# A change to a kernel

A Trainium2 kernel in Tile for eight cores. Each change is traced through the code before it is run; then its result is given, and at the end why.

## The inputs

From the reference program:

~~~python
kernel_name = 'mk_prb_d1_jaxref_r8_9901a1'
~~~

The reference program's inputs, by name, type and shape, before any split over the cores:

~~~text
L0_attn_x: bfloat16 [2, 512, 256]
L0_attn_Wq: bfloat16 [256, 256]
L0_attn_Wk: bfloat16 [256, 64]
L0_attn_Wv: bfloat16 [256, 64]
L0_attn_Wo: bfloat16 [256, 256]
L0_ffn_SU_ug: bfloat16 [256]
L0_ffn_SU_dp: bfloat16 [1024]
L0_ffn_Wscale_ug: bfloat16 [2048]
L0_ffn_Wscale_dp: bfloat16 [256]
L0_ffn_W_up: bfloat16 [1024, 256]
L0_ffn_W_gate: bfloat16 [1024, 256]
L0_ffn_W_down: bfloat16 [256, 1024]
~~~

## The kernel

This version passes the check below.

~~~python
from contextlib import ExitStack
import numpy as np
import ml_dtypes
from concourse import bass, mybir
from concourse.libnrt import PhysicalAddress, get_dma_mask_from_physical, logical_to_physical_core_id
BF = mybir.dt.bfloat16
F32 = mybir.dt.float32
ALU = mybir.AluOpType
ACTF = mybir.ActivationFunctionType
AX = mybir.AxisListType
GROUPS = [list(range(8))]
def input_shard_spec():
    g = ("core_b", "hbm")
    return {
        "L0_attn_x": ("core_a", None, None),
        "L0_ffn_W_up": (g, None),
        "L0_ffn_W_gate": (g, None),
        "L0_ffn_SU_dp": (g,),
    }
def _const_tables():
    bf = ml_dtypes.bfloat16
    p = np.arange(128)
    ident = np.eye(128, dtype=np.float32)
    had = np.array([[(-1.0) ** bin(a & b).count("1") for b in p] for a in p], dtype=np.float32)
    sel = np.zeros((128, 4, 32), np.float32)
    for q in p:
        sel[q, :, q % 32] = 1.0
    aug = np.zeros((128, 8), np.float32)
    aug[:, 0] = p % 32 == 16
    common = np.concatenate([ident, aug, had, -had, sel.reshape(128, 128)], axis=1).astype(bf)
    own = np.zeros((4, 128, 640), np.float32)
    h4 = np.array([[(-1.0) ** bin(a & b).count("1") for b in range(4)] for a in range(4)])
    for i in range(4):
        key = (4 * np.arange(32)[None, :] + np.arange(4)[:, None]).reshape(-1)
        tok = 4 * (p % 32) + i
        own[i, :, 0:128] = np.where(key[None, :] > tok[:, None], -1e30, 0.0)
        for a in range(4):
            own[i, :, 128 + 128 * a:256 + 128 * a] = h4[i, a] * ident
    return common, own.astype(bf)
ORDER = """
xe1:A xe0:D wtr0:P svT:D xq0:D we0:D xq1:D K0:P K1:P diag0:D Q0:P Q1:P we1:A fold1:P qT3:D kT:A diag1:D suh:G
A3:P qTr:D m3_1:D svb:P m3_0:D svT2:A A20_2:P wF1:A fold0:P wF0:A dT0:P p3lo:P dT1:P m20_3:D dTe:A m20_2:D
g1:P g0:P q3lo:D A20_0:P B3_0:P sgh:G th1:A m3_2:D m3_3:D sc1:G sc2:G th0:A h1_1:D e3_1:A e3_0:A u1:P us1:A
V:P m20_0:D p20hi:P u0:P us0:A gwm:P m20_1:D vaug:A q20hi:D h1_0:D p20lo:P q20lo:D p3hi:P gwe:A B20_2:P
e20_3:A A1_2:P q3hi:D e20_2:A B20_0:P h_0:D m1_2:D h_1:D B3_2:P e3_2:A A1_0:P e20_0:A dn0:P m1_3:D m1_1:D
dn1:P e3_3:A m1_0:D p1:P q1:D pe0:A pv20_0:P pv20_3:P pv20_2:P B1:P e20_1:A e1_2:A pv3_0:P pv3_3:P pe1:D
pv3_1:P pv3_2:P pv20_1:P e1_0:A f20a:D pv1_2:P pv1_0:P e1_1:A send:G e1_3:A pv1_1:P f3a:D pv1_3:P f1a:D
f20b:P f3b:P f20c:D FX:P f1b:P f3c:D f1c:D FR:P FW:P fin:D
"""
BANKS = """
a1_0:2 a1_1:6 a1_2:6 a1_3:1 a20_0:2 a20_1:0 a20_2:1 a20_3:7 a3_0:0 a3_1:4 a3_2:3 a3_3:5 b1_0:2 b1_1:7 b1_2:6
b1_3:1 b20_0:5 b20_1:3 b20_2:0 b20_3:2 b3_0:7 b3_1:4 b3_2:4 b3_3:7 dp:2 fp0:6 fp1:2 gp:7 kp:0 n1:2 n20hi:4
n20lo:5 n3hi:4 n3lo:0 op:1 pg0:1 pg1:6 po0:0 po1:4 pu0:3 pu1:5 pv1:6 pv20:5 pv3:0 qp:1 svp:3 svp2:6 tp1:6
tp20:5 tp3:0 tw0:4 tw1:2 tx0:0 tx1:1 vp:6
"""
NWARM = 9
def _mask(src, dst, n, skip=0):
    free = get_dma_mask_from_physical(src, dst)
    es = [e for e in range(16) if free >> e & 1]
    return es
def kernel(tc, ins, outs):
    nc = tc.nc
    out = outs[0]
    common_np, own_np = _const_tables()
    common_d = nc.inline_tensor(common_np, name="ctab")
    own_d = nc.inline_tensor(own_np, name="otab")
    ET = mybir.EngineType
    x_d = ins["L0_attn_x"]
    with (
        tc.sbuf_pool(name="const", bufs=1) as cp,
        tc.sbuf_pool(name="work", bufs=1) as wp,
        tc.sbuf_pool(name="rot", bufs=3) as rp,
        ExitStack() as stack,
        tc.manual_schedule(),
    ):
        order = [e.split(":") for e in ORDER.split()]
        bank_of = {k: int(v) for k, v in (e.split(":") for e in BANKS.split())}
        pools = [stack.enter_context(tc.psum_pool(name=f"pb{b}", bufs=1)) for b in range(8)]
        tiles = {}
        def T(name, dt=F32):
            if name not in tiles:
                b = bank_of[name]
                tiles[name] = pools[b].tile([128, 512 if dt == F32 else 1024], dt, name=f"pb{b}", tag=f"pb{b}")
            return tiles[name]
        x_sb = cp.tile([128, 4, 256], BF, name="x_sb")
        xv = x_d[0].rearrange("(p i) d -> p i d", i=4)
        common = cp.tile([128, 520], BF, name="common")
        wk_sb = cp.tile([128, 2, 64], BF, name="wk_sb")
        wq_sb = cp.tile([128, 2, 256], BF, name="wq_sb")
        own = cp.tile([128, 640], BF, name="own")
        wv_sb = cp.tile([128, 2, 64], BF, name="wv_sb")
        up_sb = cp.tile([128, 2, 256], BF, name="up_sb")
        ga_sb = cp.tile([128, 2, 256], BF, name="ga_sb")
        sva = cp.tile([6, 128], BF, name="sva")
        svb = cp.tile([4, 128], BF, name="svb")
        wd_sb = cp.tile([128, 2, 1024], BF, name="wd_sb")
        wo_sb = cp.tile([64, 4, 256], BF, name="wo_sb")
        x_own = cp.tile([128, 256], BF, name="x_own")
        std = wp.tile([128, 4], F32, name="std")
        eps = wp.tile([128, 1], F32, name="eps")
        dmy = wp.tile([128, 8], F32, name="dmy")
        fill = wp.tile([128, 512], BF, name="fill")
        wkp = cp.tile([128, 2, 4, 32], BF, name="wkp")
        wqp = cp.tile([128, 2, 4, 4, 32], BF, name="wqp")
        nmz = wp.tile([128, 4, 4, 32], BF, name="nmz")
        vaug = wp.tile([128, 4, 4, 17], BF, name="vaug")
        gath = wp.tile([128, 8, 256], BF, name="gath")
        def kxm(w):
            return w[:, :].rearrange("(c p) n -> p c n", p=128)
        nc.sync.dma_start(out=x_sb[:, 0:2, :], in_=xv[:, 0:2, :])
        nc.scalar.dma_start(out=x_sb[:, 2:4, :], in_=xv[:, 2:4, :])
        nc.vector.memset(fill[:], 0.0)
        nc.vector.memset(eps[:], 1e-5)
        nc.vector.memset(dmy[:], 1.0)
        nc.scalar.activation(out=dmy[:, 5:6], in_=eps[:], func=ACTF.Sqrt)
        nc.vector.memset(wkp[:], 0.0)
        nc.vector.memset(wqp[:], 0.0)
        nc.vector.memset(nmz[:], 0.0)
        nc.vector.memset(vaug[:], 1.0)
        wu = pools[bank_of["tw0"]].tile([128, 512], F32, name="wu", tag=f"pb{bank_of['tw0']}")
        for k in range(NWARM):
            nc.tensor.matmul(wu[:], lhsT=fill[:, 0:128], rhs=fill[:], start=True, stop=True)
        nc.scalar.dma_start(out=common[:, 0:136], in_=common_d[:, 0:136])
        nc.sync.dma_start(out=wk_sb[:], in_=kxm(ins["L0_attn_Wk"]))
        nc.scalar.dma_start(out=ga_sb[:], in_=kxm(ins["L0_ffn_W_gate"]))
        nc.sync.dma_start(out=up_sb[:], in_=kxm(ins["L0_ffn_W_up"]))
        nc.scalar.dma_start(out=wq_sb[:], in_=kxm(ins["L0_attn_Wq"]))
        nc.gpsimd.dma_start(out=sva[0:2, :], in_=ins["L0_ffn_SU_ug"][:].rearrange("(c p) -> c p", p=128))
        nc.gpsimd.dma_start(out=sva[2:4, :], in_=ins["L0_ffn_SU_dp"][:].rearrange("(c p) -> c p", p=128))
        nc.gpsimd.dma_start(out=sva[4:6, :], in_=ins["L0_ffn_Wscale_dp"][:].rearrange("(c p) -> c p", p=128))
        nc.gpsimd.memset(gath[:], 0.0)
        i_ve = nc.vector.partition_id() & 3
        nc.vector.tensor_copy(out=dmy[:, 4:5], in_=dmy[:, bass.ds(i_ve, 1)])
        i_sp = nc.sync.partition_id() & 3
        nc.sync.dma_start(out=own[:], in_=own_d[bass.ds(i_sp, 1), :, :].rearrange("o p n -> p (o n)"))
        nc.sync.dma_start(out=common[:, 136:520], in_=common_d[:, 136:520])
        wsu = ins["L0_ffn_Wscale_ug"][:].rearrange("(u i c p) -> u i c p", u=2, i=4, c=2)
        for u in range(2):
            nc.sync.dma_start(out=svb[2 * u:2 * u + 2, :], in_=wsu[u, bass.ds(i_sp, 1), :, :].rearrange("i c p -> (i c) p"))
        nc.sync.dma_start(out=wd_sb[:], in_=kxm(ins["L0_ffn_W_down"]))
        nc.sync.dma_start(out=wv_sb[:], in_=kxm(ins["L0_attn_Wv"]))
        wov = ins["L0_attn_Wo"][:, :].rearrange("(g h d) e -> g d h e", g=4, h=4)
        for g in range(4):
            nc.sync.dma_start(out=wo_sb[16 * g:16 * g + 16], in_=wov[g])
        nc.sync.dma_start(out=x_own[:], in_=xv[:, bass.ds(i_sp, 1), :].rearrange("p o d -> p (o d)"))
        ident = common[:, 0:128]
        aug = common[:, 128:129]
        had = common[:, 136:264]
        nhad = common[:, 264:392]
        sel = common[:, 392:520]
        mneg = own[:, 0:128]
        xn = wp.tile([128, 4, 256], BF, name="xn")
        mv = wp.tile([128, 4, 2], F32, name="mv")
        rstd = wp.tile([128, 4], F32, name="rstd")
        def bn(t):
            st = rp.tile([128, 6], F32, name="st")
            nc.vector.bn_stats(out=st[:], in_=x_sb[:, t, :])
            return st
        def ag(t, st):
            nc.vector.bn_aggr(out=mv[:, t, :], in_=st[:])
        def sq(hf):
            s = slice(2 * hf, 2 * hf + 2)
            nc.scalar.activation(out=std[:, s], in_=mv[:, s, 1], func=ACTF.Sqrt, bias=eps[:, 0:1])
        def rc(hf):
            s = slice(2 * hf, 2 * hf + 2)
            nc.vector.reciprocal(out=rstd[:, s], in_=std[:, s])
        xnT = wp.tile([128, 2, 4, 4, 32], BF, name="xnT")
        tx = [T("tx0", BF), T("tx1", BF)]
        def nrm(t):
            nc.vector.tensor_scalar(out=xn[:, t, :], in0=x_sb[:, t, :], scalar1=mv[:, t, 0:1], scalar2=rstd[:, t:t + 1],
                                    op0=ALU.subtract, op1=ALU.mult)
            for c in range(2):
                nc.tensor.transpose(tx[c][:, t * 128:(t + 1) * 128], xn[:, t, c * 128:(c + 1) * 128], ident)
        wT = wp.tile([128, 2, 512], BF, name="wT")
        def wtr(hc):
            t = T(f"tw{hc}", BF)
            for u, w in ((1, ga_sb), (0, up_sb)):
                for c in range(2):
                    nc.tensor.transpose(t[:, u * 256 + c * 128:u * 256 + (c + 1) * 128], w[:, c, hc * 128:(hc + 1) * 128], ident)
        s0, s1 = bn(0), bn(1)
        ag(0, s0)
        ag(1, s1)
        sq(0)
        s2, s3 = bn(2), bn(3)
        rc(0)
        ag(2, s2)
        ag(3, s3)
        sq(1)
        nc.tensor.transpose(T("svp", BF)[:, 0:6], sva[:], ident[0:6, 0:6])
        nrm(0)
        nrm(1)
        wtr(1)
        rc(1)
        nrm(2)
        nrm(3)
        nc.scalar.activation(out=dmy[:, 6:7], in_=std[:, 3:4], func=ACTF.Exp)
        nc.gpsimd.tensor_copy(out=wkp[:, :, :, 0:16], in_=wk_sb[:].rearrange("p c (g d) -> p c g d", g=4))
        for c in range(2):
            nc.gpsimd.tensor_copy(out=wqp[:, c, :, :, 0:16], in_=wq_sb[:, c, :].rearrange("p (g h d) -> p h g d", g=4, h=4))
        svT = wp.tile([128, 6], F32, name="svT")
        svT2 = wp.tile([128, 4], F32, name="svT2")
        suh = wp.tile([128, 2], F32, name="suh")
        sgh = wp.tile([128, 2], F32, name="sgh")
        sc = wp.tile([128, 2], F32, name="sc")
        xq = wp.tile([128, 2, 4, 32], BF, name="xq")
        kT = wp.tile([128, 4, 4, 32], BF, name="kT")
        qT = wp.tile([128, 4, 4, 32], BF, name="qT")
        qTf = qT[:].rearrange("p j h q -> p (j h q)")
        diag = wp.tile([128, 2, 512], BF, name="diag")
        wF = wp.tile([128, 2, 512], BF, name="wF")
        dT = wp.tile([128, 2, 256], BF, name="dT")
        gw = wp.tile([128, 2, 256], BF, name="gw")
        qa = wp.tile([128, 4, 128], BF, name="qa")
        hT = wp.tile([128, 2, 512], BF, name="hT")
        parts = wp.tile([128, 4, 256], BF, name="parts")
        recv = wp.tile([128, 4, 256], BF, name="recv")
        attT = wp.tile([64, 4, 4, 32], BF, name="attT")
        fin = wp.tile([128, 256], BF, name="fin")
        def copy(e, out, in_):
            if e == "A":
                nc.scalar.copy(out=out, in_=in_)
            else:
                nc.vector.tensor_copy(out=out, in_=in_)
        def scaled(e, out, in_, ap):
            if e == "A":
                nc.scalar.activation(out=out, in_=in_, func=ACTF.Identity, scale=ap)
            else:
                nc.vector.tensor_scalar(out=out, in0=in_, scalar1=ap, scalar2=None, op0=ALU.mult)
        OPS = {}
        def xe(c):
            src = tx[c][:, 0:512].rearrange("p (i kb q) -> p i kb q", i=4, kb=4)
            return lambda e: copy(e, xnT[:, c].rearrange("p kb i q -> p i kb q"), src)
        def kmm(c):
            return lambda e: nc.tensor.matmul(T("kp")[:], lhsT=wkp[:, c].rearrange("p g d -> p (g d)"),
                                              rhs=xnT[:, c].rearrange("p kb i q -> p (kb i q)"), start=(c == 0), stop=(c == 1))
        def qmm(c):
            def f(e):
                qv = T("qp")[:].rearrange("p (j h q) -> p j h q", j=4, h=4)
                for h in range(4):
                    nc.tensor.matmul(qv[:, :, h, :], lhsT=wqp[:, c, h].rearrange("p g d -> p (g d)"), rhs=xq[:, c],
                                     start=(c == 0 and h == 0), stop=(c == 1), skip_group_check=True)
            return f
        for c in range(2):
            OPS[f"wtr{c}"] = lambda e, c=c: wtr(c)
            OPS[f"xe{c}"] = xe(c)
            OPS[f"xq{c}"] = lambda e, c=c: nc.vector.tensor_copy(
                out=xq[:, c], in_=xnT[:, c, :, bass.ds(i_ve, 1), :].rearrange("p kb o q -> p kb (o q)"))
            OPS[f"we{c}"] = lambda e, c=c: copy(e, wT[:, c, :], T(f"tw{c}")[:, 0:512])
            OPS[f"K{c}"] = kmm(c)
            OPS[f"Q{c}"] = qmm(c)
            OPS[f"diag{c}"] = lambda e, c=c: nc.vector.tensor_scalar(
                out=diag[:, c, :], in0=own[:, 128:640], scalar1=svT[:, 4 + c:5 + c], scalar2=None, op0=ALU.mult)
        OPS["svT"] = lambda e: copy(e, svT[:], T("svp")[:, 0:6])
        OPS["suh"] = lambda e: nc.gpsimd.tensor_scalar(out=suh[:], in0=svT[:, 0:2], scalar1=1.0 / 16.0, scalar2=None, op0=ALU.mult)
        def kT_ev(e):
            if e == "A":
                nc.scalar.activation(out=kT[:].rearrange("p kb i q -> p (kb i q)"), in_=T("kp")[:], func=ACTF.Identity, scale=0.25, bias=aug)
            else:
                nc.vector.tensor_scalar(out=kT[:].rearrange("p kb i q -> p (kb i q)"), in0=T("kp")[:], scalar1=0.25, scalar2=augf[:, 0:1],
                                        op0=ALU.mult, op1=ALU.add)
        OPS["kT"] = kT_ev
        OPS["qT3"] = lambda e: copy(e, qTf[:, 384:512], T("qp")[:, 384:512])
        OPS["qTr"] = lambda e: copy(e, qTf[:, 0:384], T("qp")[:, 0:384])
        def fold(m):
            def f(e):
                for c in range(2):
                    nc.tensor.matmul(T(f"fp{m}")[:], lhsT=(nhad if (m and c) else had), rhs=wT[:, c, :], start=(c == 0), stop=(c == 1))
            return f
        def svb_t(e):
            nc.tensor.transpose(T("svp2", BF)[:, 0:4], svb[:], ident[0:4, 0:4])
        OPS["svb"] = svb_t
        OPS["svT2"] = lambda e: copy(e, svT2[:], T("svp2")[:, 0:4])
        OPS["sgh"] = lambda e: nc.gpsimd.tensor_scalar(out=sgh[:], in0=svT2[:, 2:4], scalar1=0.5, scalar2=None, op0=ALU.mult)
        OPS["sc1"] = lambda e: nc.gpsimd.tensor_mul(out=sc[:], in0=sgh[:], in1=svT2[:, 0:2])
        OPS["sc2"] = lambda e: nc.gpsimd.tensor_mul(out=sc[:], in0=sc[:], in1=svT[:, 2:4])
        def v_mm(e):
            for kb in range(4):
                for c in range(2):
                    nc.tensor.matmul(T("vp")[:, kb * 64:(kb + 1) * 64], lhsT=xnT[:, c, kb].rearrange("p i q -> p (i q)"),
                                     rhs=wv_sb[:, c, :], start=(c == 0), stop=(c == 1))
        OPS["V"] = v_mm
        OPS["vaug"] = lambda e: copy(e, vaug[:, :, :, 0:16], T("vp")[:, 0:256].rearrange("p (kb g d) -> p kb g d", kb=4, g=4))
        def dT_mm(bc):
            def f(e):
                for co in range(2):
                    for a in range(4):
                        nc.tensor.matmul(T("dp")[:, bc * 256 + co * 128:bc * 256 + (co + 1) * 128],
                                         lhsT=wd_sb[:, co, a * 256 + bc * 128:a * 256 + (bc + 1) * 128],
                                         rhs=diag[:, co, a * 128:(a + 1) * 128], start=(a == 0), stop=(a == 3))
            return f
        OPS["dTe"] = lambda e: copy(e, dT[:].rearrange("p b e -> p (b e)"), T("dp")[:])
        def gw_mm(e):
            for m in range(2):
                for c in range(2):
                    nc.tensor.matmul(T("gp")[:, m * 256:(m + 1) * 256], lhsT=(nhad if (m and c) else had), rhs=dT[:, c, :],
                                     start=(c == 0), stop=(c == 1))
        def gw_ev(e):
            o = gw[:].rearrange("p b e -> p (b e)")
            if e == "A":
                nc.scalar.mul(out=o, in_=T("gp")[:], mul=1.0 / 32.0)
            else:
                nc.vector.tensor_scalar(out=o, in0=T("gp")[:], scalar1=1.0 / 32.0, scalar2=None, op0=ALU.mult)
        OPS["gwm"] = gw_mm
        OPS["gwe"] = gw_ev
        def a_mm(js, gs):
            def f(e):
                nm = "".join(map(str, js))
                off = 0
                for j in js:
                    n = (j + 1) * 128
                    for g in gs:
                        r = slice(32 * g, 32 * g + 32)
                        nc.tensor.matmul(T(f"a{nm}_{g}")[:, off:off + n], lhsT=qT[r, j].rearrange("p h q -> p (h q)"),
                                         rhs=kT[r, 0:j + 1].rearrange("p kb i q -> p (kb i q)"), start=(off == 0), stop=False, skip_group_check=True)
                    for g in gs:
                        r = slice(32 * g, 32 * g + 32)
                        nc.tensor.matmul(T(f"a{nm}_{g}")[:, off + n - 128:off + n], lhsT=sel[r, :], rhs=mneg[r, :],
                                         start=False, stop=True, skip_group_check=True)
                    off += n
            return f
        def a_red(js, g):
            def f(e):
                nm = "".join(map(str, js))
                off = 0
                for j in js:
                    n = (j + 1) * 128
                    nc.vector.tensor_reduce(out=nmz[:, j, g, 16:17], in_=T(f"a{nm}_{g}")[:, off:off + n], axis=AX.X, op=ALU.max, negate=True)
                    off += n
            return f
        def jsl(js):
            return slice(js[-1], js[0] + 1, 2) if len(js) == 2 else slice(js[0], js[0] + 1)
        def place(js, name, g0=0, g1=4):
            def f(e):
                nmp = T(name)
                for k, j in enumerate(sorted(js)):
                    nc.tensor.matmul(nmp[32 * g0:32 * g1, k * 128:(k + 1) * 128], lhsT=nmz[:, j, g0:g1].rearrange("p g d -> p (g d)"), rhs=ident,
                                     start=True, stop=True, skip_group_check=True)
            return f
        def qadd(js, name, g0=0, g1=4):
            def f(e):
                n = len(js)
                r = slice(32 * g0, 32 * g1)
                nc.vector.tensor_tensor(out=qa[r, jsl(js), :], in0=T(name)[r, 0:128 * n].rearrange("p (j n) -> p j n", j=n),
                                        in1=qT[r, jsl(js)].rearrange("p j h q -> p j (h q)"), op=ALU.add)
            return f
        def b_mm(js, gs):
            def f(e):
                nm = "".join(map(str, js))
                off = 0
                for j in js:
                    n = (j + 1) * 128
                    for kb in range(j + 1):
                        for g in gs:
                            r = slice(32 * g, 32 * g + 32)
                            nc.tensor.matmul(T(f"b{nm}_{g}")[:, off + kb * 128:off + (kb + 1) * 128], lhsT=kT[r, kb].rearrange("p i q -> p (i q)"),
                                             rhs=qa[r, j, :], start=(kb == 0 and off == 0), stop=False, skip_group_check=True)
                    for g in gs:
                        r = slice(32 * g, 32 * g + 32)
                        nc.tensor.matmul(T(f"b{nm}_{g}")[:, off + n - 128:off + n], lhsT=mneg[r, :], rhs=sel[r, :],
                                         start=False, stop=True, skip_group_check=True)
                    off += n
            return f
        P = {}
        def b_exp(js, g):
            def f(e):
                nm = "".join(map(str, js))
                n = sum(j + 1 for j in js) * 128
                P[nm, g] = wp.tile([128, n], BF, name=f"P{nm}_{g}")
                nc.scalar.activation(out=P[nm, g][:], in_=T(f"b{nm}_{g}")[:, 0:n], func=ACTF.Exp)
            return f
        def pvmul(js, g):
            def f(e):
                nm = "".join(map(str, js))
                pv = T("pv" + nm)
                off = 0
                for j in js:
                    o = sorted(js).index(j) * 68 + g * 17
                    for kb in range(j + 1):
                        nc.tensor.matmul(pv[:, o:o + 17], lhsT=P[nm, g][:, off + kb * 128:off + (kb + 1) * 128], rhs=vaug[:, kb, g, :],
                                         start=(kb == 0), stop=(kb == j))
                    off += (j + 1) * 128
            return f
        att = {}
        def fin_a(js):
            def f(e):
                nm = "".join(map(str, js))
                m = len(js)
                rec = wp.tile([128, 4 * m], F32, name=f"rec{nm}")
                pvv = T("pv" + nm)[:, 0:m * 68].rearrange("p (g d) -> p g d", g=4 * m)
                nc.vector.reciprocal(out=rec[:].unsqueeze(2), in_=pvv[:, :, 16:17])
                att[nm] = wp.tile([128, 4 * m, 16], BF, name=f"att{nm}")
                nc.vector.tensor_tensor(out=att[nm][:], in0=pvv[:, :, 0:16], in1=rec[:].unsqueeze(2).broadcast_to([128, 4 * m, 16]), op=ALU.mult)
            return f
        def fin_b(js):
            def f(e):
                nm = "".join(map(str, js))
                tp = T("tp" + nm, BF)
                for k in range(len(js)):
                    nc.tensor.transpose(tp[0:64, k * 128:(k + 1) * 128], att[nm][:, 4 * k:4 * k + 4].rearrange("p g d -> p (g d)"), ident)
            return f
        def fin_c(js):
            def f(e):
                nm = "".join(map(str, js))
                m = len(js)
                copy(e, attT[:, :, jsl(js), :].rearrange("p h j q -> p j h q"),
                     T("tp" + nm)[0:64, 0:m * 128].rearrange("p (j h q) -> p j h q", j=m, h=4))
            return f
        OPS["A3"] = a_mm([3], (0, 1, 2, 3))
        for p, nm in ((0, "lo"), (2, "hi")):
            OPS[f"A20_{p}"] = a_mm([2, 0], (p, p + 1))
            OPS[f"A1_{p}"] = a_mm([1], (p, p + 1))
            OPS[f"p3{nm}"] = place([3], f"n3{nm}", p, p + 2)
            OPS[f"q3{nm}"] = qadd([3], f"n3{nm}", p, p + 2)
            OPS[f"p20{nm}"] = place([2, 0], f"n20{nm}", p, p + 2)
            OPS[f"q20{nm}"] = qadd([2, 0], f"n20{nm}", p, p + 2)
            OPS[f"B3_{p}"] = b_mm([3], (p, p + 1))
            OPS[f"B20_{p}"] = b_mm([2, 0], (p, p + 1))
        OPS["p20"] = place([2, 0], "n20")
        OPS["q20"] = qadd([2, 0], "n20")
        OPS["p1"] = place([1], "n1")
        OPS["q1"] = qadd([1], "n1")
        OPS["B1"] = b_mm([1], (0, 1, 2, 3))
        for g in range(4):
            for nm, js in (("3", [3]), ("20", [2, 0]), ("1", [1])):
                OPS[f"m{nm}_{g}"] = a_red(js, g)
                OPS[f"e{nm}_{g}"] = b_exp(js, g)
                OPS[f"pv{nm}_{g}"] = pvmul(js, g)
        for nm, js in (("3", [3]), ("20", [2, 0]), ("1", [1])):
            OPS[f"f{nm}a"] = fin_a(js)
            OPS[f"f{nm}b"] = fin_b(js)
            OPS[f"f{nm}c"] = fin_c(js)
        def ffn_mm(m, u):
            def f(e):
                for c in range(2):
                    nc.tensor.matmul(T(f"p{'ug'[u]}{m}")[:], lhsT=wF[:, c, u * 256 + m * 128:u * 256 + (m + 1) * 128],
                                     rhs=xnT[:, c].rearrange("p kb i q -> p i kb q"), start=(c == 0), stop=(c == 1))
            return f
        th = [wp.tile([128, 512], BF, name=f"th{m}") for m in range(2)]
        us = [wp.tile([128, 512], BF, name=f"us{m}") for m in range(2)]
        h1 = [wp.tile([128, 512], BF, name=f"h1{m}") for m in range(2)]
        def down_mm(ih):
            def f(e):
                for k in range(2):
                    for m in range(2):
                        nc.tensor.matmul(T(f"po{ih}")[:, k * 256:(k + 1) * 256], lhsT=hT[:, m, (2 * ih + k) * 128:(2 * ih + k + 1) * 128],
                                         rhs=gw[:, m, :], start=(m == 0), stop=(m == 1))
            return f
        def h_mul(m):
            def f(e):
                g = nc.vector if e == "D" else nc.gpsimd
                g.tensor_tensor(out=hT[:, m, :], in0=h1[m][:], in1=us[m][:], op=ALU.mult)
            return f
        for m in range(2):
            OPS[f"fold{m}"] = fold(m)
            OPS[f"wF{m}"] = lambda e, m=m: scaled(e, wF[:, m, :], T(f"fp{m}")[:], suh[:, m:m + 1])
            OPS[f"dT{m}"] = dT_mm(m)
            OPS[f"g{m}"] = ffn_mm(m, 1)
            OPS[f"u{m}"] = ffn_mm(m, 0)
            OPS[f"th{m}"] = lambda e, m=m: nc.scalar.activation(out=th[m][:], in_=T(f"pg{m}")[:], func=ACTF.Tanh, scale=sgh[:, m:m + 1])
            OPS[f"us{m}"] = lambda e, m=m: scaled(e, us[m][:], T(f"pu{m}")[:], sc[:, m:m + 1])
            OPS[f"h1_{m}"] = lambda e, m=m: nc.vector.scalar_tensor_tensor(
                out=h1[m][:], in0=th[m][:], scalar=1.0, in1=T(f"pg{m}")[:], op0=ALU.add, op1=ALU.mult)
            OPS[f"h_{m}"] = h_mul(m)
            OPS[f"dn{m}"] = down_mm(m)
            OPS[f"pe{m}"] = lambda e, m=m: copy(e, parts[:, 2 * m:2 * m + 2, :].rearrange("p k e -> p (k e)"), T(f"po{m}")[:])
        def f_x(e):
            nc.tensor.matmul(T("op")[:, 0:256], lhsT=ident, rhs=x_own[:], start=True, stop=False, skip_group_check=True)
        def f_r(e):
            for k in range(4):
                nc.tensor.matmul(T("op")[:, 0:256], lhsT=ident, rhs=recv[:, k, :], start=False, stop=False, skip_group_check=True)
        def f_w(e):
            for h in range(4):
                nc.tensor.matmul(T("op")[:, 0:256], lhsT=attT[:, h].rearrange("p j q -> p (j q)"), rhs=wo_sb[:, h, :], start=False,
                                 stop=(h == 3), skip_group_check=True)
        OPS["FX"] = f_x
        OPS["FR"] = f_r
        OPS["FW"] = f_w
        OPS["fin"] = lambda e: copy(e, fin[:], T("op")[:, 0:256])
        names = [n for n, _ in order]
        cut = max(names.index(n) for n in ("suh", "sgh", "sc1", "sc2")) + 1
        for n, e in order[:cut]:
            OPS[n](e)
        with tc.collective(replica_groups=GROUPS, shared_outs=[recv[:], gath[:]], sems=2) as cc:
            s_ffn, s_out = cc.sems
            def send_parts(e):
                for arm in tc.SwitchCoreId([mybir.EngineType.Pool], n=512):
                    base = arm.logical - arm.logical % 8
                    rank = arm.logical % 8
                    me = arm.pa.phys
                    tr, used = [], 0
                    for k in range(4):
                        dst = logical_to_physical_core_id(base + rank // 4 * 4 + k, arm.node_id_4)
                        pa = PhysicalAddress.from_phys(dst, node_id=arm.node_id_4)
                        es = [e for e in _mask(me, dst, 4) if not used >> e & 1][:4]
                        assert len(es) == 4
                        mask = sum(1 << e for e in es)
                        used |= mask
                        tr.append(bass.RemoteDMATransfer(dma_engine_mask=mask, srcs=[parts[:, k, :]],
                                                         dsts=[bass.Dst(recv[:, rank % 4, :], rid=pa.rid, pnc=pa.pnc, write_sem=s_ffn.sem)]))
                    cc.remote_dma_fused(tr)
                cc.wait_inc(s_ffn, 16, acquire=[recv[:]])
            OPS["send"] = send_parts
            for n, e in order[cut:]:
                OPS[n](e)
            for arm in tc.SwitchCoreId([mybir.EngineType.Pool], n=512):
                base = arm.logical - arm.logical % 8
                rank = arm.logical % 8
                me = arm.pa.phys
                dst = logical_to_physical_core_id(base, arm.node_id_4)
                pa = PhysicalAddress.from_phys(dst, node_id=arm.node_id_4)
                es = _mask(me, dst, 16)
                mask = sum(1 << e for e in es[:8])
                cc.remote_dma_fused([bass.RemoteDMATransfer(dma_engine_mask=mask, srcs=[fin[:]],
                                     dsts=[bass.Dst(gath[:, rank, :], rid=pa.rid, pnc=pa.pnc, write_sem=s_out.sem)])])
                if rank == 0:
                    cc.wait_inc(s_out, 64, acquire=[gath[:]])
        ov = out[:, :, :].rearrange("b (p i) d -> p b (i d)", i=4)
        nc.sync.dma_start(out=ov, in_=gath[:].rearrange("p (b i) d -> p b (i d)", b=2))
~~~

## The check

Each version is built for the chip and then run in the instruction-level simulator with its race detector on. The run must end, and the outputs must be finite and agree with the reference within bounds. A version can fail by a data race, a semaphore race, a deadlock, NaN or inf, wrong values, a read of memory that it has not written, or a refusal by the build. The simulator fills memory that was never written with NaN and refuses most reads of bytes that still belong to an earlier tile. Tile gives a tile its slot at its first write; tiles of one tag take their slots in the order in which the code first writes them, while other ready work may be reordered; a deadlock over slots is found when the kernel is built.

## Change 1, to the kernel above

~~~diff
--- before.py
+++ after.py
@@ -509,10 +509,10 @@
                 dst = logical_to_physical_core_id(base, arm.node_id_4)
                 pa = PhysicalAddress.from_phys(dst, node_id=arm.node_id_4)
                 es = _mask(me, dst, 16)
-                mask = sum(1 << e for e in es[:8])
+                mask = sum(1 << e for e in es[:4])
                 cc.remote_dma_fused([bass.RemoteDMATransfer(dma_engine_mask=mask, srcs=[fin[:]],
                                      dsts=[bass.Dst(gath[:, rank, :], rid=pa.rid, pnc=pa.pnc, write_sem=s_out.sem)])])
                 if rank == 0:
-                    cc.wait_inc(s_out, 64, acquire=[gath[:]])
+                    cc.wait_inc(s_out, 32, acquire=[gath[:]])
         ov = out[:, :, :].rearrange("b (p i) d -> p b (i d)", i=4)
         nc.sync.dma_start(out=ov, in_=gath[:].rearrange("p (b i) d -> p b (i d)", b=2))
~~~

### Trace

1. The diff, in order. Hunk line one: `mask = sum(1 << e for e in es[:8])` becomes `es[:4]`, the DMA engine mask of the final transfer `fin` to `gath[:, rank, :]` on the base core. Hunk line two: `cc.wait_inc(s_out, 64, acquire=[gath[:]])` becomes 32, met only where `rank == 0`. Touched: semaphore `s_out`, buffers `fin` and `gath`. No PSUM bank, pool tag or tile shape changes.

2. What one transfer adds to the semaphore. The untouched exchange gives a measure. `send_parts` takes `[:4]` engines per transfer, with `assert len(es) == 4`, and writes `recv[:, rank % 4, :]` on core `base + rank // 4 * 4 + k`. A receiver such as rank 5 is the target of ranks 4, 5, 6 and 7, one transfer each. Its wait is `cc.wait_inc(s_ffn, 16, ...)`. Four transfers of four engines reach 16 at one increment per engine. The old final gather agrees: 8 transfers x 8 engines = 64. The Trainium skill's DMA page describes each participating engine posting a strongly ordered +1 after its data; it says this of ordinary DMAs, and the two constants here fit it for the remote ones.

3. The new count by hand. Rank 0: `dst` is the base core, 4 bits, `s_out` +4, slot `gath[:, 0, :]`. Rank 1: +4, slot 1, total 8. Rank 4: total 20 after ranks 0 through 4. Rank 7: +4, slot 7, total 32. The wait is 32, so it is met exactly when all 32 engine shares have posted.

4. Can any rank supply fewer than four engines, leaving the total under 32 for ever? `_mask` ignores `n` and `skip` and returns every engine in the route's free mask. For ranks 4 to 7 the route to `base` is not covered by the assertion in `send_parts`, which stays inside the group of four. The old count settles it: 64 had to be reached from eight masks capped at eight bits, so every one of them had eight engines. Each therefore has at least four, and `es[:4]` is full on each arm.

5. Can the wait pass early, with part of `gath` still in flight? The maximum total is 32, and the threshold equals it. Any one missing share leaves 31 or less. The send to `recv` uses `s_ffn.sem`, a separate element of `sems=2`, so no other increment can fill `s_out`. An early pass is excluded by that arithmetic.

6. Is a four-engine mask legal for this shape? `fin` is [128, 256] bf16, and 128 partitions over four engines are 32 each, 512 bytes per row. `parts[:, k, :]` is likewise 128 rows of 512 bytes, and goes out on masks of exactly four bits. The same split is already exercised. The row destination `gath[:, rank, :]` is unchanged at 512 bytes in a [128, 8, 256] tile.

7. Could the selected engines conflict with the earlier send? The first four in `es` may be the ones that `send_parts` used on the same core, and the former first eight included the same four. The two sends write different tiles, `recv` and `gath`, and have different sources, `parts` and `fin`. Sharing a ring delays data and does not mix it; each semaphore increment follows its own data.

8. Source and destination order. `fin` is written by the DVE in `OPS["fin"]` before the second switch and read as `srcs=[fin[:]]`; that dependency does not involve the mask. `gath` has `nc.gpsimd.memset(gath[:], 0.0)` ahead of the collective, where it is listed in `shared_outs`, so the readiness of the receiver is handled as before. Slots by `rank` are disjoint, 0 to 7.

9. The final read. `nc.sync.dma_start(out=ov, in_=gath[:]...)` follows `acquire=[gath[:]]` on rank 0. On ranks 1 to 7 nothing is received into `gath` and no wait is made; their copy reads the memset zeros. Neither fact depends on the number of engines. Fewer engines may lengthen the transfer, which alters time only.

10. Weighing. The riskiest access is rank 0's read of `gath` after the lowered threshold. It is closed by `es[:4]` on eight senders giving exactly the 32 of `cc.wait_inc(s_out, 32, ...)`, with the full masks inferred from the old 64. No hang, early release or illegal operand is left, so the forecast is that the version passes with unchanged values.

Verdict before the run: it passes the check (chance of passing: 96 in 100).

### Result

The version passed the check.

## Why change 1 passed

A near version deadlocked:

~~~text
concourse.bass_interp.DeadlockException: Deadlock detected!
 Core 0 deadlocked waiting for Sem102 (collective_1_88), sem=96 is_ge 128 in instruction I-6461
 Core 0 deadlocked waiting for Sem97 (barrier_Pool_Activation_PE_DVE_SP_release), sem=0 is_ge 1 in instruction I-3863
~~~

From that version to this one:

~~~diff
--- before.py
+++ after.py
@@ -510,9 +510,9 @@
                 pa = PhysicalAddress.from_phys(dst, node_id=arm.node_id_4)
                 es = _mask(me, dst, 16)
-                mask = sum(1 << e for e in es[:16])
+                mask = sum(1 << e for e in es[:4])
                 cc.remote_dma_fused([bass.RemoteDMATransfer(dma_engine_mask=mask, srcs=[fin[:]],
                                      dsts=[bass.Dst(gath[:, rank, :], rid=pa.rid, pnc=pa.pnc, write_sem=s_out.sem)])])
                 if rank == 0:
-                    cc.wait_inc(s_out, 128, acquire=[gath[:]])
+                    cc.wait_inc(s_out, 32, acquire=[gath[:]])
         ov = out[:, :, :].rearrange("b (p i) d -> p b (i d)", i=4)
         nc.sync.dma_start(out=ov, in_=gath[:].rearrange("p (b i) d -> p b (i d)", b=2))
~~~

The count could break most easily. Each sender posts one increment per engine in its mask, so the count that `wait_inc(s_out, N)` declares is reached only if the eight masks hold at least N bits in all; the call itself executes nothing, and it is the later read of `gath` that waits. Here `es[:4]` gives 8 x 4 = 32, and `cc.wait_inc(s_out, 32, acquire=[gath[:]])` announces 32. The threshold equals the total, so rank 0's output copy out of `gath` cannot be released before all shares have landed.

`es` lists only the engines that `get_dma_mask_from_physical` leaves free, and a slice of a short list raises no error. The near version took `es[:16]` and announced 128. Its message shows `sem=96 is_ge 128` on Core 0: 96 increments over eight senders average 12, so at least some masks held fewer than 16 engines. The missing 32 never come, and the second line, a barrier release still at 0, is likely a consequence. The passing kernel with `es[:8]` reached 64, which shows at least eight free engines on every route; four are therefore always there. The rule comes from the code's constants and the message; how the 96 divides over ranks is not printed.

On a chip. No chip run of this version is shown, and a pass in the simulator leaves that open.

The trace in hindsight. The forecast was right. Steps 3 to 5 decided it: 8 x 4 = 32 against an announced 32, with full masks inferred in step 4 from the old 64. The recounts hold: 4 x 4 = 16 for `s_ffn`, 8 x 8 = 64, 20 after ranks 0 through 4, 512 bytes for 256 bf16 values.

One statement is false, in step 9: that no wait is made on ranks 1 to 7. Their arms announce nothing, but the copy stands after the join of the switch, so it waits there too for the largest count over the arms, 32, up to which the join pads the other arms. It is therefore released without any transfer into their `gath`, and the forecast is unaffected. Step 2 carried the Trainium skill's account of ordinary DMAs over to remote ones by fit with the constants; the pass agrees with it. Step 4 rested on the passing count because the free masks are not printed, and the near run's 96 confirms that they can fall short of sixteen. The result settles the doubt of step 7 about shared engines only for the simulator.

To carry over. When a change alters the engine mask of a remote DMA and its announced count, add up the mask bits over all senders and compare with the count, checking that the free-engine list is long enough for the slice on every route.
